# A change to a kernel

A Trainium2 kernel in Tile for eight cores. Each change is traced through the code before it is run; then its result is given, and at the end why.

## The inputs

From the reference program:

~~~python
kernel_name = 'mk_xattn_ffn_d1_seqx_r4_634a4f'
~~~

The reference program's inputs, by name, type and shape, before any split over the cores:

~~~text
x: bfloat16 [8, 256, 512]
ctx_2048: bfloat16 [8, 256, 512]
L0_xattn_time_decay: bfloat16 [512]
L0_xattn_time_first: bfloat16 [512]
L0_ffn_gate_weight: bfloat16 [64, 512]
L0_ffn_Wg: bfloat16 [64, 352, 512]
L0_ffn_Wu: bfloat16 [64, 352, 512]
L0_ffn_Wd: bfloat16 [64, 512, 352]
L0_ffn_Sg: bfloat16 [704, 512]
L0_ffn_Su: bfloat16 [704, 512]
L0_ffn_Sd: bfloat16 [512, 704]
~~~

## The kernel

This version passes the check below.

~~~python
import numpy as np
from concourse import mybir
import concourse.bass as bass
from concourse.kernels.custom_comms.mesh import tile_mesh_einops_device
from concourse.libnrt import PhysicalAddress
from concourse.replica_groups import get_dma_mask_from_physical, logical_to_physical_core_id
bf = mybir.dt.bfloat16
f32 = mybir.dt.float32
i32 = mybir.dt.int32
u32 = mybir.dt.uint32
A = mybir.AluOpType
AF = mybir.ActivationFunctionType
AX = mybir.AxisListType
E8 = ("core_a", "core_b", "hbm")
RG = [list(range(8))]
NEG = -1e38
NT = 2048
DUM = 192
WKV_ORDER = (
        "kk1G kk2V kk0G P2V s2V P0V kk3G f2r2A s0G P3V dm2V P1V dr2A f22A f1r0V dm0V f1r2A d22A de2A s3G s1V B2V f2r0A n2a2G "
        "d20A dr0A dm3V f20A de0A dm1V ev2G f12A As2V dr1A d23A ev0G As0V de1A d21A f10A B0V f1r1A n2a0G den2G dn22V ev1V ev3G "
        "ln2A f11A ex2A dr3A f2r1A t10V t12G n2b2G de3A den0V f21A B1V *19 dn20G f1r3A ln0A n2c2G As1V den1V x12V f13A n2b0G ex0A "
        "f2r3A n2a1G B3V dn21V As3V den3V t11G f23A n2c0G ln1A n2b1V x10V t13V ex1A n2c1V x1b2A dn23G n2a3G x1l2V x11G x1b0A "
        "x1b1G mm2P *1 x1l1G n2b3V x1l0V mm0P *1 ln3A ex3A n2c3V x13V mm1P *1 x1b3V x1l3V mm3P "
)
def input_shard_spec():
    return {
        "x": (E8, None, None),
        "ctx_2048": (E8, None, None),
        "L0_ffn_Wg": (E8, None, None),
        "L0_ffn_Wu": (E8, None, None),
        "L0_ffn_Wd": (E8, None, None),
    }
def _const_table():
    r = np.arange(128)
    R, e, h = r // 16, (r // 2) % 8, r % 2
    j = 2 * R + h
    mprev = ((e[:, None] == e[None, :]) & (j[:, None] < j[None, :])).astype(np.float32)
    esel = (e[:, None] == np.arange(8)[None, :]).astype(np.float32)
    cols = np.stack([e * 4096.0, np.where(j == 15, (e + 1) * 4096.0, 0.0), h * 8.0 + R], 1)
    q = np.arange(16)
    p = (q[None, :] % 2) * 96 + r[:, None]
    m191 = (p == 191).astype(np.float32)
    sdum = np.where(m191 > 0, NT + DUM - 1, 0)
    return np.concatenate([mprev, esel, cols, p, m191, sdum, 1 - m191], 1).astype(np.float32)
def kernel(tc, ins, outs):
    nc = tc.nc
    x, ctx = ins["x"], ins["ctx_2048"]
    Wg, Wu, Wd = ins["L0_ffn_Wg"], ins["L0_ffn_Wu"], ins["L0_ffn_Wd"]
    Sg, Su, Sd = ins["L0_ffn_Sg"], ins["L0_ffn_Su"], ins["L0_ffn_Sd"]
    gate, td, tf = ins["L0_ffn_gate_weight"], ins["L0_xattn_time_decay"], ins["L0_xattn_time_first"]
    out = outs[0]
    V, S, G, PE = nc.vector, nc.scalar, nc.gpsimd, nc.tensor
    with (
        tc.tile_pool(name="c", bufs=1) as cp,
        tc.tile_pool(name="w", bufs=1) as wp,
        tc.tile_pool(name="dram", bufs=1, space=bass.MemoryType.DRAM) as dp,
        tc.tile_pool(name="ps", bufs=1, space=bass.MemoryType.PSUM) as pp,
        tc.tile_pool(name="r", bufs=2) as rp,
    ):
        kpc = tc.tile_pool(name="k", bufs=1)
        kp = kpc.__enter__()
        def ps(tag, bufs, shape, dt=f32):
            return pp.tile(shape, dt, tag=tag, bufs=bufs, name=f"ps{tag}")
        def after(later, earlier):
            tc.add_manual_dep(later if isinstance(later, mybir.Instruction) else later.ins, earlier.ins.name,
                              mybir.DependencyInfo(mybir.DependencyClass.NoSync, mybir.DependencyReason.DATA), reason="queue order")
        def exchange(out_ap, in_ap, stream, behind=None, trail=None, sizes=None, **pattern):
            with tc.collective(replica_groups=RG, shared_outs=[out_ap], sems=1, stream=stream) as cc:
                if behind is not None:
                    after(cc.barrier_signals[0], behind)
                inc = cc.remote_dma_broadcast_einops(out_ap, in_ap, remote_sem=cc.sems[0], sizes=sizes, **pattern)
                if trail is not None:
                    after(cc.triggers[-1], trail)
                cc.wait_inc(cc.sems[0], inc, acquire=[out_ap])
            return cc.triggers[-1]
        class Line:
            def __init__(self):
                self.last = None
            def __call__(self, i):
                if self.last is not None:
                    after(i, self.last)
                self.last = i
                return i
        class Queue:
            gate = last = None
            def group(self):
                self.gate = self.last
            def _put(self, i):
                if self.gate is not None:
                    after(i, self.gate)
                self.last = i
                return i
            def matmul(self, *a, **k):
                return self._put(nc.tensor.matmul(*a, **k))
            def transpose(self, *a, **k):
                return self._put(nc.tensor.transpose(*a, **k))
        PQ = Queue()
        PA = lambda shape, dt=f32: ps("A", 3, shape, dt)
        PT = lambda shape, dt=f32: ps("T", 1, shape, dt)
        PL = lambda shape, dt=f32: ps("L", 2, shape, dt)
        PO = lambda shape, dt=f32: ps("O", 2, shape, dt)
        S.preload_act_table_set("natural_log_exp_and_others")
        xT = cp.tile([128, 4, 256], bf, name="xT")
        vT = cp.tile([128, 4, 256], bf, name="vT")
        gTb = cp.tile([128, 4, 64], bf, name="gTb")
        nc.sync.dma_start_transpose(out=xT[:], in_=x[0, :, :])
        nc.sync.dma_start_transpose(out=vT[:], in_=ctx[0, :, :])
        nc.sync.dma_start_transpose(out=gTb[:], in_=gate[:, :])
        wu8 = cp.tile([8, 128], bf, name="wu8")
        S.dma_start(out=wu8[0:4, :], in_=td.rearrange("(k p) -> k p", p=128))
        S.dma_start(out=wu8[4:8, :], in_=tf.rearrange("(k p) -> k p", p=128))
        tab = nc.inline_tensor(_const_table(), name="xconst")
        NCOL = 128 + 8 + 3 + 64
        ct = cp.tile([128, NCOL], f32, name="ct")
        S.dma_start(out=ct[:], in_=tab[:, :])
        esel, ecol = ct[:, 128:136], ct[:, 136:139]
        pcon, m191, sdum, n191 = (ct[0:96, 139 + 16 * i:155 + 16 * i] for i in range(4))
        ones = cp.tile([128, 128], bf, name="ones")
        V.memset(ones[:], 1.0)
        onem = cp.tile([128, 128], bf, name="onem")
        V.memset(onem[:], 1.0 / 512)
        ident = cp.tile([128, 128], bf, name="ident")
        G.affine_select(out=ident[:], in_=ones[:], compare_op=A.is_equal, fill=0.0, base=0, pattern=[[-1, 128]], channel_multiplier=1)
        triu = cp.tile([128, 128], bf, name="triu")
        G.affine_select(out=triu[:], in_=ones[:], compare_op=A.is_ge, fill=0.0, base=0, pattern=[[1, 128]], channel_multiplier=-1)
        rho = cp.tile([128, 8, 192], f32, name="rho")
        G.iota(rho[:], pattern=[[4096, 8], [1, 192]], base=0, channel_multiplier=0, allow_small_or_imprecise_dtypes=True)
        mprev = cp.tile([128, 128], bf, name="mprev")
        G.tensor_copy(out=mprev[:], in_=ct[:, 0:128])
        eselb = cp.tile([128, 8], bf, name="eselb")
        G.tensor_copy(out=eselb[:], in_=esel)
        epsT = cp.tile([128, 1], f32, name="epsT")
        V.memset(epsT[:], 1e-5)
        yp = dp.tile([NT + DUM, 512], bf, name="yp")
        old = dp.tile([8, 512], bf, name="old")
        hd = dp.tile([NT + DUM, 512], bf, name="hd")
        sgT = wp.tile([128, 4, 704], bf, name="sgT")
        suT = wp.tile([128, 4, 704], bf, name="suT")
        sdT = wp.tile([128, 6, 512], bf, name="sdT")
        nc.sync.dma_start_transpose(out=sgT[:], in_=Sg[:, :])
        nc.sync.dma_start_transpose(out=suT[:], in_=Su[:, :])
        nc.sync.dma_start_transpose(out=sdT[:, 0:5, :], in_=Sd[:, 0:640])
        nc.sync.dma_start_transpose(out=sdT[:, 5:6, :], in_=Sd[:, 576:704])
        wgT = [wp.tile([128, 4, 2, 352], bf, name=f"wg{e}") for e in range(4)]
        wuT = [wp.tile([128, 4, 2, 352], bf, name=f"wu{e}") for e in range(4)]
        wdT = [wp.tile([128, 3, 2, 512], bf, name=f"wd{e}") for e in range(4)]
        load_q = Line()
        def load(send, behind=None):
            i = load_q(send())
            if behind is not None:
                tc.add_manual_dep(i.ins, behind.ins.name, mybir.DependencyInfo(mybir.DependencyClass.Sync, mybir.DependencyReason.DATA), reason="order of the DMA queue")
        def pair(i, parts=1):
            sends = []
            for w, W in ((wgT[i], Wg), (wuT[i], Wu)):
                n = 2 // parts
                for e in range(0, 2, n):
                    sends.append((w[:, :, e:e + n, :], W[2 * i + e:2 * i + e + n].rearrange("e m c -> (e m) c")))
            es = slice(2 * i, 2 * i + 2)
            wd = Wd[es].rearrange("e c m -> (e c) m")
            sends += [(wdT[i][:, 0:2], wd[:, 0:256]), (wdT[i][:, 2:3], wd[:, 224:352])]
            return [(lambda dst=dst, src=src: nc.sync.dma_start_transpose(out=dst.rearrange("p k e m -> p k (e m)"), in_=src)) for dst, src in sends]
        zt = cp.tile([128, 1024], bf, name="zt")
        V.memset(zt[:], 0.0)
        dummy = lambda d: lambda: nc.sync.dma_start(out=d[NT:NT + DUM, :].rearrange("(p k) c -> p (k c)", p=96), in_=zt[0:96, :])
        zero = lambda i: lambda: nc.sync.dma_start(out=yp[i * 256:(i + 1) * 256, :].rearrange("(p k) c -> p (k c)", p=128), in_=zt[:])
        for send in pair(0) + [dummy(hd)] + pair(1)[0:1]:
            load(send)
        vq, sq_, gq, pq = Line(), Line(), Line(), Line()
        kk = kp.tile([128, 4, 256], f32, name="kk")
        xc = kp.tile([128, 4, 256], f32, name="xc")
        sq = kp.tile([128, 4, 256], bf, name="sq")
        rs = kp.tile([128, 256], f32, name="rs")
        mp = PA([128, 256])
        for k in range(4):
            pq(PE.matmul(mp[:], lhsT=onem[:], rhs=xT[:, k, :], start=(k == 0), stop=(k == 3)))
        wups = PL([128, 8], bf)
        pq(PE.transpose(wups[:], wu8[:], ident[0:8, 0:8]))
        wu = cp.tile([128, 8], f32, name="wu")
        nw = cp.tile([128, 4], f32, name="nw")
        nu = cp.tile([128, 4], f32, name="nu")
        gmp = PL([128, 64])
        for k in range(4):
            pq(PE.matmul(gmp[:], lhsT=onem[:], rhs=gTb[:, k, :], start=(k == 0), stop=(k == 3)))
        vp = PA([128, 256])
        for k in range(4):
            vq(V.tensor_tensor(out=xc[:, k, :], in0=xT[:, k, :], in1=mp[:], op=A.subtract))
            sq_(S.activation(out=sq[:, k, :], in_=xc[:, k, :], func=AF.Square))
            pq(PE.matmul(vp[:], lhsT=onem[:], rhs=sq[:, k, :], start=(k == 0), stop=(k == 3)))
        gc = kp.tile([128, 4, 64], f32, name="gc")
        vq(V.tensor_tensor(out=gc[:], in0=gTb[:], in1=gmp[:].unsqueeze(1).to_broadcast([128, 4, 64]), op=A.subtract))
        ghi = cp.tile([128, 4, 64], bf, name="ghi")
        gq(G.tensor_copy(out=ghi[:], in_=gc[:]))
        glo = cp.tile([128, 4, 64], bf, name="glo")
        gq(G.tensor_tensor(out=glo[:], in0=gc[:], in1=ghi[:], op=A.subtract))
        sq_(S.activation(out=wu[:, 4:8], in_=wups[:, 4:8], func=AF.Copy))
        sq_(S.activation(out=nw[:], in_=wups[:, 0:4], func=AF.Exp))
        sq_(S.activation(out=nu[:], in_=wups[:, 4:8], func=AF.Copy, scale=-1.0))
        sq_(S.activation(out=wu[:, 0:4], in_=nw[:], func=AF.Copy, scale=-1.0))
        sq_(S.activation(out=rs[:], in_=vp[:], func=AF.Ln, bias=epsT[:]))
        sq_(S.activation(out=rs[:], in_=rs[:], func=AF.Exp, scale=-0.5))
        Pp = kp.tile([128, 4, 257], f32, name="Pp")
        Ap = kp.tile([128, 4, 257], f32, name="Ap")
        Bp = kp.tile([128, 4, 257], f32, name="Bp")
        G.memset(Pp[:, :, 0:1], NEG)
        G.memset(Ap[:, :, 0:1], 0.0)
        G.memset(Bp[:, :, 0:1], 0.0)
        x1 = kp.tile([128, 4, 256], f32, name="x1")
        x1b = cp.tile([128, 4, 256], bf, name="x1b")
        x1l = kp.tile([128, 4, 256], bf, name="x1l")
        lgp = PA([128, 2, 64])
        mp2 = PA([128, 256])
        names = ("dec", "d2", "e1", "e2", "ev")
        tmps = [{nm: kp.tile([128, 256], f32, name=f"w{nm}{c}")[:] for nm in names} for c in range(4)]
        for c in range(4):
            tmps[c]["s"] = tmps[c]["n2"] = kk[:, c, :]
            tmps[c]["den"] = xc[:, c, :]
        chunks_done = []
        def stage(op, c, eng):
            t = tmps[c]
            nw_c, u_c, nu_c, w_c = nw[:, c:c + 1], wu[:, 4 + c:5 + c], nu[:, c:c + 1], wu[:, c:c + 1]
            P0, A0, B0 = Pp[:, c, 0:256], Ap[:, c, 0:256], Bp[:, c, 0:256]
            vc = vT[:, c, :]
            E = {"V": V, "A": S, "G": G, "P": PE}[eng]
            def relu(out, bias, flip, flip_bias):
                if eng == "A":
                    return S.activation(out=out, in_=t["s"], func=AF.Relu, bias=flip_bias if flip else bias, scale=-1.0 if flip else 1.0)
                return V.tensor_scalar(out=out, in0=t["s"], scalar1=bias, scalar2=0.0, op0=A.add, op1=A.min if flip else A.max)
            def tt(out, a, b, o):
                return E.tensor_tensor(out=out, in0=a, in1=b, op=o)
            def ex(out, a, scale):
                return S.activation(out=out, in_=a, func=AF.Exp, scale=scale)
            if op == "kk":
                return tt(kk[:, c, :], xc[:, c, :], rs[:], A.mult)
            if op == "P":
                return V.tensor_tensor_scan(out=Pp[:, c, 1:257], data0=w_c.to_broadcast([128, 256]), data1=kk[:, c, :], initial=NEG, op0=A.add, op1=A.max)
            if op == "s":
                return tt(t["s"], kk[:, c, :], P0, A.subtract)
            if op == "dr":
                return relu(t["dec"], nw_c, False, None)
            if op == "de":
                return ex(t["dec"], t["dec"], -1.0)
            if op == "dm":
                return E.tensor_scalar(out=t["d2"], in0=t["s"], scalar1=nw_c, scalar2=0.0, op0=A.add, op1=A.min)
            if op == "d2":
                return ex(t["d2"], t["d2"], 1.0)
            if op == "f1r":
                return relu(t["e1"], u_c, False, None)
            if op == "f1":
                return ex(t["e1"], t["e1"], -1.0)
            if op == "f2r":
                t["flip"] = eng == "A"
                return relu(t["e2"], u_c, True, nu_c)
            if op == "f2":
                return ex(t["e2"], t["e2"], -1.0 if t["flip"] else 1.0)
            if op == "B":
                return V.tensor_tensor_scan(out=Bp[:, c, 1:257], data0=t["dec"], data1=t["d2"], initial=0.0, op0=A.mult, op1=A.add)
            if op == "ev":
                return tt(t["ev"], t["d2"], vc, A.mult)
            if op == "As":
                return V.tensor_tensor_scan(out=Ap[:, c, 1:257], data0=t["dec"], data1=t["ev"], initial=0.0, op0=A.mult, op1=A.add)
            if op == "den":
                return tt(t["den"], t["e1"], B0, A.mult)
            if op == "dn2":
                return tt(t["den"], t["den"], t["e2"], A.add)
            if op == "ln":
                return S.activation(out=t["den"], in_=t["den"], func=AF.Ln)
            if op == "ex":
                return ex(t["den"], t["den"], -1.0)
            if op == "n2a":
                return tt(t["n2"], t["e2"], vc, A.mult)
            if op == "t1":
                return tt(t["ev"], t["e1"], A0, A.mult)
            if op == "n2b":
                return tt(t["n2"], t["n2"], t["ev"], A.add)
            if op == "n2c":
                return tt(t["n2"], t["n2"], t["den"], A.mult)
            if op == "x1":
                return tt(x1[:, c, :], t["n2"], xT[:, c, :], A.add)
            if op == "x1b":
                return S.activation(out=x1b[:, c, :], in_=x1[:, c, :], func=AF.Copy) if eng == "A" else E.tensor_copy(out=x1b[:, c, :], in_=x1[:, c, :])
            if op == "x1l":
                return tt(x1l[:, c, :], x1[:, c, :], x1b[:, c, :], A.subtract)
            first, last = not chunks_done, len(chunks_done) == 3
            chunks_done.append(c)
            pq(PE.matmul(mp2[:], lhsT=onem[:], rhs=x1b[:, c, :], start=first, stop=last))
            for a, b in ((x1b, ghi), (x1b, glo), (x1l, ghi)):
                for tt_ in range(2):
                    i = pq(PE.matmul(lgp[:, tt_, :], lhsT=a[:, c, tt_ * 128:(tt_ + 1) * 128], rhs=b[:, c, :],
                                     start=(first and b is ghi and a is x1b and tt_ == 0), stop=(last and a is x1l and tt_ == 1)))
            return i
        lines = {"V": vq, "A": sq_, "G": gq, "P": pq}
        warm_ps = PL([64, 256])
        def warm(n):
            for _ in range(n):
                i = pq(PE.matmul(warm_ps[:], lhsT=ident[:, 0:64], rhs=zt[:, 0:256], start=True, stop=True))
                yield i
        for word in WKV_ORDER.split():
            if word[0] == "*":
                behind = vq.last.ins.name
                for i in warm(int(word[1:])):
                    tc.add_manual_dep(i.ins, behind, mybir.DependencyInfo(mybir.DependencyClass.Sync, mybir.DependencyReason.DATA), reason="in time with the scan")
                continue
            lines[word[-1]](stage(word[:-2], int(word[-2]), word[-1]))
        wkv_pool = gq.last
        xb2 = cp.tile([128, 4, 256], bf, name="xb2")
        vtp = PL([128, 2])
        tps = [PO([128, 512], bf), PT([128, 512], bf)]
        for k in range(4):
            vq(V.tensor_tensor(out=xb2[:, k, :], in0=x1[:, k, :], in1=mp2[:], op=A.subtract))
            sq_(S.activation(out=sq[:, k, :], in_=xb2[:, k, :], func=AF.Square))
        for what, k in (("turn", 0), ("turn", 1), ("var", 0), ("turn", 2), ("var", 1), ("turn", 3), ("var", 2), ("var", 3)):
            for t in range(2):
                if what == "turn":
                    pq(PE.transpose(tps[t][:, k * 128:(k + 1) * 128], xb2[:, k, t * 128:(t + 1) * 128], ident[:]))
                else:
                    pq(PE.matmul(vtp[:, t:t + 1], lhsT=sq[:, k, t * 128:(t + 1) * 128], rhs=onem[:, 0:1], start=(k == 0 and t == 0), stop=(k == 3 and t == 1)))
            if what == "turn" and k < 2:
                for _ in warm(1):
                    pass
        rst = cp.tile([128, 2], f32, name="rst")
        sq_(S.activation(out=rst[:], in_=vtp[:], func=AF.Ln, bias=epsT[:]))
        sq_(S.activation(out=rst[:], in_=rst[:], func=AF.Exp, scale=-0.5))
        PQ.last = pq.last
        shs = {}
        def shared_mm(which, t, half, pool):
            PQ.group()
            ps_ = pool([128, 352])
            for k in range(4):
                PQ.matmul(ps_[:], lhsT=xb2[:, k, t * 128:(t + 1) * 128], rhs=(sgT, suT)[which][:, k, half * 352:(half + 1) * 352], start=(k == 0), stop=(k == 3))
            shs[which, t, half] = ps_
        shared_mm(0, 0, 0, PA)
        shared_mm(1, 0, 0, PA)
        gm = kp.tile([128, 2, 8], f32, name="gm")
        vq(V.tensor_reduce(out=gm[:].rearrange("p t g -> p (t g)"), in_=lgp[:].rearrange("p t (g e) -> p (t g) e", e=8), axis=AX.X, op=A.max))
        g8 = kp.tile([128, 2, 8], f32, name="g8")
        for t in range(2):
            vq(V.max(out=g8[:, t, :], in_=gm[:, t, :]))
        pen = kp.tile([128, 2, 8], f32, name="pen")
        vq(V.tensor_tensor(out=pen[:], in0=gm[:], in1=g8[:, :, 2:3].to_broadcast([128, 2, 8]), op=A.is_ge))
        vq(V.tensor_scalar(out=pen[:], in0=pen[:], scalar1=-1.0, scalar2=1e30, op0=A.add, op1=A.mult))
        ml = kp.tile([128, 2, 64], f32, name="ml")
        vq(V.tensor_tensor(out=ml[:].rearrange("p t (g e) -> p (t g) e", e=8), in0=lgp[:].rearrange("p t (g e) -> p (t g) e", e=8),
                           in1=pen[:].rearrange("p t g -> p (t g)").unsqueeze(2).to_broadcast([128, 16, 8]), op=A.add))
        nb = kp.tile([128, 2], f32, name="nb")
        vq(V.scalar_tensor_tensor(out=nb[:], in0=g8[:, :, 0], scalar=-1.0, in1=rst[:], op0=A.mult, op1=A.mult))
        m8 = kp.tile([128, 2, 8], f32, name="m8")
        for t in range(2):
            vq(V.max(out=m8[:, t, :], in_=ml[:, t, :]))
        sel = kp.tile([128, 2, 64], bf, name="sel")
        vq(V.tensor_tensor(out=sel[:], in0=ml[:], in1=m8[:, :, 5:6].to_broadcast([128, 2, 64]), op=A.is_ge))
        ex = kp.tile([128, 2, 64], f32, name="ex")
        den_s = kp.tile([128, 2], f32, name="den_s")
        for t in range(2):
            sq_(S.activation(out=ex[:, t, :], in_=lgp[:, t, :], func=AF.Exp, scale=rst[:, t:t + 1], bias=nb[:, t:t + 1], accum_out=den_s[:, t:t + 1]))
        htok = cp.tile([128, 2, 512], bf, name="htok")
        for t in range(2):
            vq(V.tensor_scalar(out=htok[:, t, :], in0=tps[t][:], scalar1=rst[:, t:t + 1], scalar2=None, op0=A.mult))
        vq(V.reciprocal(out=den_s[:], in_=den_s[:]))
        wsel = kp.tile([128, 2, 64], bf, name="wsel")
        for t in range(2):
            vq(V.scalar_tensor_tensor(out=wsel[:, t, :], in0=ex[:, t, :], scalar=den_s[:, t:t + 1], in1=sel[:, t, :], op0=A.mult, op1=A.mult))
        LW = cp.tile([64, 2, 256], bf, name="LW")
        lwp = [PO([64, 256]), warm_ps]
        PQ.group()
        for t in range(2):
            PQ.matmul(lwp[t][:, 0:128], lhsT=sel[:, t, :], rhs=triu[:], start=True, stop=True)
        shared_mm(0, 0, 1, PA)
        PQ.group()
        for t in range(2):
            PQ.matmul(lwp[t][:, 128:256], lhsT=wsel[:, t, :], rhs=ident[:], start=True, stop=True)
        shared_mm(1, 0, 1, PL)
        vq(V.tensor_copy(out=LW[:, 0, :], in_=lwp[0][:]))
        lw_act = S.activation(out=LW[:, 1, :], in_=lwp[1][:], func=AF.Copy)
        X = cp.tile([128, 260], bf, name="X")
        hdv = hd[0:NT, :].rearrange("(k R p) f -> k R p f", R=8, k=2)
        sent = exchange(hdv[0], htok[:, 0, :], "h", behind=wkv_pool, repeat="R p f -> S R p f")
        sent = exchange(X[:, 0:256], LW[:], "w", behind=wkv_pool, trail=sent, rearrange="R (S e) h f -> S (R e h) f")
        sent = exchange(hdv[1], htok[:, 1, :], "g", behind=wkv_pool, trail=sent, repeat="R p f -> S R p f")
        kpc.__exit__(None, None, None)
        lpc = tc.tile_pool(name="late", bufs=1, reuse_waits="tile")
        lt = lpc.__enter__()
        sact = cp.tile([128, 6, 256], bf, name="sact")
        base = cp.tile([128, 2, 512], f32, name="base")
        ats = [rp.tile([128, 704], bf, name="at") for _ in range(2)]
        def shared_gate(t, half):
            sg = rp.tile([128, 352], bf, name="sg")
            after(S.activation(out=sg[:], in_=shs[0, t, half][:], func=AF.Silu, scale=rst[:, t:t + 1]), lw_act)
            V.scalar_tensor_tensor(out=ats[t][:, half * 352:(half + 1) * 352], in0=shs[1, t, half][:], scalar=rst[:, t:t + 1], in1=sg[:], op0=A.mult, op1=A.mult)
        def shared_turn(t):
            PQ.group()
            ps_ = PT([128, 6, 128], bf)
            for c in range(6):
                m0 = c * 128 if c < 5 else 576
                PQ.transpose(ps_[:, c, :], ats[t][:, m0:m0 + 128], ident[:])
            if t == 0:
                V.tensor_copy(out=sact[:, :, 0:128], in_=ps_[:])
            else:
                S.activation(out=sact[:, :, 128:256], in_=ps_[:], func=AF.Copy)
        outs_ps = {}
        def shared_out(t, cs=range(6)):
            PQ.group()
            if 0 in cs:
                outs_ps[t] = PO([128, 512])
            o = outs_ps[t]
            tok = slice(t * 128, (t + 1) * 128)
            for c in cs:
                lo = 64 if c == 5 else 0
                PQ.matmul(o[:], lhsT=sact[lo:128, c, tok], rhs=sdT[lo:128, c, :], start=(c == 0), stop=False)
            if 5 in cs:
                for k in range(4):
                    PQ.matmul(o[:, k * 128:(k + 1) * 128], lhsT=x1b[:, k, tok], rhs=ident[:], start=False, stop=(k == 3))
                S.activation(out=base[:, t, :], in_=o[:], func=AF.Copy)
        shared_gate(0, 0)
        shared_gate(0, 1)
        shared_mm(0, 1, 0, PA)
        shared_mm(1, 1, 0, PA)
        shared_gate(1, 0)
        shared_turn(0)
        shared_mm(0, 1, 1, PA)
        cnt = cp.tile([128, 1], f32, name="cnt")
        V.tensor_copy(out=cnt[:], in_=X[:, 127:128])
        cps = PL([128, 16])
        PQ.group()
        PQ.matmul(cps[:, 0:1], lhsT=mprev[:], rhs=X[:, 127:128], start=True, stop=True)
        PQ.matmul(cps[:, 8:16], lhsT=X[:, 127:128].to_broadcast([128, 128]), rhs=eselb[:], start=True, stop=True)
        shared_mm(1, 1, 1, PA)
        shared_gate(1, 1)
        ab = cp.tile([128, 2], f32, name="ab")
        V.tensor_tensor(out=ab[:, 0:1], in0=cps[:, 0:1], in1=ecol[:, 0:1], op=A.add)
        V.tensor_scalar(out=ab[:, 1:2], in0=ab[:, 0:1], scalar1=cnt[:], scalar2=ecol[:, 1:2], op0=A.add, op1=A.max)
        nem = cp.tile([128, 8], f32, name="nem")
        V.tensor_scalar(out=nem[:], in0=cps[:, 8:16], scalar1=-1.0, scalar2=191.0, op0=A.add, op1=A.max)
        V.scalar_tensor_tensor(out=rho[:, :, 191], in0=nem[:], scalar=-191.0, in1=rho[:, :, 191], op0=A.add, op1=A.add)
        V.tensor_scalar(out=X[:, 256:257], in0=cps[:, 0:1], scalar1=-1.0, scalar2=None, op0=A.mult)
        V.scalar_tensor_tensor(out=X[:, 257:258], in0=cps[:, 0:1], scalar=-1.0, in1=X[:, 256:257], op0=A.mult, op1=A.subtract)
        G.tensor_copy(out=X[:, 258:259], in_=ecol[:, 2:3])
        oh = cp.tile([128, 8, 192], bf, name="oh")
        tokf = cp.tile([96, 16], f32, name="tokf")
        wsl = cp.tile([96, 16], f32, name="wsl")
        pl = cp.tile([96, 16], f32, name="pl")
        idg = cp.tile([96, 16], i32, name="idg")
        ids = cp.tile([96, 16], i32, name="ids")
        tmp = cp.tile([96, 16], f32, name="tmp")
        chain, m01s = [], []
        def finish(steps):
            for _ in steps:
                pass
        def lists(e0, e1, PS=PL):
            es, gs, n = slice(e0, e1), slice(2 * e0, 2 * e1), e1 - e0
            qs = range(2 * e0, 2 * e1)
            ga = rp.tile([128, 2, 192], bf, name="ga")
            first = V.tensor_scalar(out=ga[:, 0:n, :], in0=rho[:, es, :], scalar1=ab[:, 0:1], scalar2=None, op0=A.is_ge)
            if chain:
                after(first, chain[-1])
            chain.append(first)
            hot = V.scalar_tensor_tensor(out=oh[:, es, :], in0=rho[:, es, :], scalar=ab[:, 1:2], in1=ga[:, 0:n, :], op0=A.is_lt, op1=A.mult)
            chain.append(hot)
            if m01s:
                after(hot, m01s[-1])
            yield
            lhs = lambda q: oh[:, q // 2, (q % 2) * 96:(q % 2) * 96 + 96]
            sp = PS([96, 4, 4])
            PQ.group()
            for i, q in enumerate(qs):
                PQ.matmul(sp[:, i, 0:3], lhsT=lhs(q), rhs=X[:, 256:259], start=True, stop=True)
            found = V.scalar_tensor_tensor(out=pl[:, gs], in0=sp[:, 0:2 * n, 0], scalar=1.0, in1=pst[:, gs], op0=A.add, op1=A.add)
            after(found, chain[-1])
            V.tensor_tensor(out=pl[:, gs], in0=pl[:, gs], in1=sp[:, 0:2 * n, 1], op=A.add)
            V.tensor_scalar(out=tokf[:, gs], in0=sp[:, 0:2 * n, 2], scalar1=128.0, scalar2=None, op0=A.mult)
            lps = []
            for q0 in range(2 * e0, 2 * e1, 2):
                if q0 > 2 * e0:
                    yield
                    PQ.group()
                lp = PL([96, 2, 256])
                lw = rp.tile([96, 2, 128], f32, name="lw")
                for i in range(2):
                    PQ.matmul(lp[:, i, :], lhsT=lhs(q0 + i), rhs=X[:, 0:256], start=True, stop=True)
                for i in range(2):
                    qc = slice(q0 + i, q0 + i + 1)
                    j1 = rp.tile([96, 128], bf, name="j1")
                    V.tensor_scalar(out=j1[:], in0=lp[:, i, 0:128], scalar1=pl[:, qc], scalar2=0.0, op0=A.is_lt, op1=A.add, accum_out=tmp[:, qc])
                S.activation(out=lw[:], in_=lp[:, :, 128:256], func=AF.Copy)
                lps.append((q0, lp, lw))
            V.tensor_tensor(out=tokf[:, gs], in0=tokf[:, gs], in1=tmp[:, gs], op=A.add)
            V.scalar_tensor_tensor(out=tmp[:, gs], in0=tokf[:, gs], scalar=float(NT), in1=pcon[:, gs], op0=A.is_ge, op1=A.mult)
            found = V.tensor_tensor(out=idg[:, gs], in0=tokf[:, gs], in1=tmp[:, gs], op=A.add)
            chain.append(found)
            after(V.tensor_tensor(out=tokf[:, gs], in0=tokf[:, gs], in1=tmp[:, gs], op=A.add), found)
            for q0, lp, lw in lps:
                yield
                found = chain[-1]
                for i in range(2):
                    qc = slice(q0 + i, q0 + i + 1)
                    j2 = rp.tile([96, 128], bf, name="j2")
                    weigh = V.scalar_tensor_tensor(out=j2[:], in0=lp[:, i, 0:128], scalar=pl[:, qc], in1=lw[:, i, :], op0=A.is_equal, op1=A.mult, accum_out=wsl[:, qc])
                    after(weigh, found)
                chain.append(weigh)
            V.tensor_tensor(out=wsl[:, gs], in0=wsl[:, gs], in1=m191[:, gs], op=A.max)
            V.tensor_tensor(out=tmp[:, gs], in0=tokf[:, gs], in1=n191[:, gs], op=A.mult)
            V.tensor_tensor(out=ids[:, gs], in0=tmp[:, gs], in1=sdum[:, gs], op=A.add)
            yield
        l0, l1 = lists(0, 1, PO), lists(1, 2, PO)
        next(l0)
        pst = cp.tile([96, 16], f32, name="pst")
        V.tensor_tensor(out=pst[:].rearrange("p (e h) -> p e h", h=2), in0=m191.rearrange("p (e h) -> p e h", h=2),
                        in1=nem[0:96, :].unsqueeze(2).to_broadcast([96, 8, 2]), op=A.mult)
        pst_op = V.tensor_tensor(out=pst[:], in0=pst[:], in1=pcon, op=A.max)
        thr = cp.tile([128, 1], f32, name="thr")
        thr_op = V.tensor_scalar(out=thr[:], in0=cps[:, 0:1], scalar1=-1.0, scalar2=192.0, op0=A.mult, op1=A.add)
        after(pst_op, chain[-1])
        after(thr_op, chain[-1])
        shared_out(0, range(0, 2))
        next(l0)
        next(l1)
        shared_out(0, range(2, 6))
        shared_turn(1)
        next(l1)
        finish(l0)
        finish(l1)
        l23 = lists(2, 4, PT)
        next(l23)
        shared_out(1, range(0, 2))
        next(l23)
        shared_out(1, range(2, 4))
        next(l23)
        gts, bts = {}, {}
        def gather(e, behind=None):
            gts[e] = []
            for q in (2 * e, 2 * e + 1):
                gt = rp.tile([96, 512], bf, name="gt", bufs=8)
                got = G.indirect_dma_start(out=gt[:], out_offset=None, in_=hd[:, :],
                                           in_offset=bass.IndirectOffsetOnAxis(ap=idg[:, q:q + 1].bitcast(u32), axis=0))
                if behind is not None:
                    after(got, behind)
                gts[e].append(gt)
            return got
        def turn(e, behind=None, halves=(0, 1)):
            PQ.group()
            cs = slice(halves[0] * 96, halves[-1] * 96 + 96)
            bt_ps = PT([128, 4, 192], bf)
            for hh in halves:
                for k in range(4):
                    PQ.transpose(bt_ps[:, k, hh * 96:(hh + 1) * 96], gts[e][hh][:, k * 128:(k + 1) * 128], ident[0:96, 0:96])
            if e not in bts:
                bts[e] = rp.tile([128, 4, 192], bf, name="bt")
            if 1 <= e <= 4 or e == 0 and halves == (0,):
                S.activation(out=bts[e][:, :, cs], in_=bt_ps[:, :, cs], func=AF.Copy)
                return
            copy = V.tensor_copy(out=bts[e][:, :, cs], in_=bt_ps[:, :, cs])
            if behind is not None:
                after(copy, behind)
            chain.append(copy)
        def up(e, halves=(0, 1), between=None):
            wg, wu_ = (w[e // 2][:, :, e % 2, :] for w in (wgT, wuT))
            bt, n = bts[e], 96 * len(halves)
            cs = slice(halves[0] * 96, halves[0] * 96 + n)
            act, sgl = (rp.tile([128, 3, 192], bf, name=name)[:, :, 0:n] for name in ("act", "sgl"))
            PQ.group()
            g01, u01, gu2 = PA([128, 2, n]), PA([128, 2, n]), PA([128, 2, n])
            for dst, wt in ((g01, wg), (u01, wu_)):
                for c in range(2):
                    for k in range(4):
                        PQ.matmul(dst[:, c, :], lhsT=wt[:, k, c * 128:(c + 1) * 128], rhs=bt[:, k, cs], start=(k == 0), stop=(k == 3))
            S.activation(out=sgl[:, 0:2, :], in_=g01[:], func=AF.Silu)
            m01s.append(V.tensor_tensor(out=act[:, 0:2, :], in0=u01[:], in1=sgl[:, 0:2, :], op=A.mult))
            if between is not None:
                between()
                PQ.group()
            for i, wt in enumerate((wg, wu_)):
                for k in range(4):
                    PQ.matmul(gu2[:, i, :], lhsT=wt[:, k, 224:352], rhs=bt[:, k, cs], start=(k == 0), stop=(k == 3))
            S.activation(out=sgl[:, 2, :], in_=gu2[:, 0, :], func=AF.Silu)
            gated = V.tensor_tensor(out=act[:, 2, :], in0=gu2[:, 1, :], in1=sgl[:, 2, :], op=A.mult)
            for hh in halves:
                acts[e, hh] = (act, (hh - halves[0]) * 96)
            return gated
        def down(e, hh):
            wd = wdT[e // 2][:, :, e % 2, :]
            q = 2 * e + hh
            act, h0 = acts.pop((e, hh))
            hs = slice(h0, h0 + 96)
            ot = rp.tile([96, 512], bf, name="ot", bufs=6)
            ca = 512 if e < 6 else 288
            for cs, pool in ((slice(0, ca), PO), (slice(ca, 512), PL)):
                if cs.start == 512:
                    continue
                o = pool([96, 512])
                PQ.group()
                PQ.matmul(o[:, cs], lhsT=act[:, 0, hs], rhs=wd[:, 0, cs], start=True, stop=False)
                PQ.matmul(o[:, cs], lhsT=act[0:96, 1, hs], rhs=wd[0:96, 1, cs], start=False, stop=False)
                PQ.matmul(o[:, cs], lhsT=act[:, 2, hs], rhs=wd[:, 2, cs], start=False, stop=True)
                if cs.start == 0:
                    S.activation(out=ot[:, cs], in_=o[:, cs], func=AF.Copy, scale=wsl[:, q:q + 1])
                else:
                    V.tensor_scalar(out=ot[:, cs], in0=o[:, cs], scalar1=wsl[:, q:q + 1], scalar2=None, op0=A.mult)
                yield
            if hh == 1:
                nc.sync.dma_start(out=old[e:e + 1, :], in_=ot[95:96, :])
            sc = G.indirect_dma_start(out=yp[:, :], out_offset=bass.IndirectOffsetOnAxis(ap=ids[:, q:q + 1].bitcast(u32), axis=0),
                                      in_=ot[:], in_offset=None, compute_op=A.add)
            if hh == 1:
                tc.declare_no_dep(sc.ins, scs[2 * e].ins, reason="the two halves of one expert's slots hold distinct rows")
            for p in (scs[2 * e - 2:2 * e] if e else ()):
                tc.add_manual_dep(sc.ins, p.ins.name, mybir.DependencyInfo(mybir.DependencyClass.Sync, mybir.DependencyReason.DATA),
                                  reason="the experts' rows add up one expert after the other")
            scs.append(sc)
            PQ.group()
        acts, scs = {}, []
        every = [lt.tile([128, 7, 256], bf, name=f"every{i}") for i in range(4)]
        mark = cp.tile([1, 4], f32, name="mark")
        late_loads = {0: [zero(i) for i in range(4)], 1: [zero(i) for i in range(4, 8)] + [dummy(yp)], 3: pair(1, 2)[2:] + pair(2, 2) + pair(3, 2)}
        marked = None
        for e in range(4):
            got = gather(e, marked)
            marked = G.memset(mark[:, e:e + 1], 0.0)
            after(marked, got)
            for send in late_loads.get(e, ()):
                load(send, marked)
        turn(0, halves=(0,))
        shared_out(1, range(4, 6))
        next(l23)
        turn(0, chain[-1], halves=(1,))
        for e in range(6):
            if e == 0:
                up(0, (0,))
                ls = lists(4, 6)
                next(ls)
            if e == 2:
                ls = lists(6, 8)
                next(ls)
            gated = up(e, (0, 1) if e else (1,))
            if e == 0:
                next(l23)
            if e in (1, 3):
                chain.append(gated)
                finish(ls)
            turn(e + 1, gated)
            if e in (0, 2):
                next(ls)
            if 0 < e < 5:
                gather(e + 3, scs[-1])
            for hh in range(2):
                finish(down(e, hh))
            if e in (0, 2):
                next(ls)
        late = scs[-1]
        for e in (6, 7):
            gated = up(e, (0,))
            if e == 6:
                turn(7, gated)
            early = down(e, 0)
            up(e, (1,), between=lambda: next(early))
            finish(early)
            finish(down(e, 1))
        th = cp.tile([64, 2], f32, name="th")
        exchange(th[:], thr[:], "w", behind=late, sizes={"h": 2, "e": 8}, rearrange="G (S e h) f -> S (G e) (h f)")
        ovf = cp.tile([64, 2, 128], bf, name="ovf")
        for t in range(2):
            V.scalar_tensor_tensor(out=ovf[:, t, :], in0=LW[:, t, 0:128], scalar=th[:, t:t + 1], in1=LW[:, t, 128:256], op0=A.is_ge, op1=A.mult)
        ypv = yp[0:NT, :].rearrange("(k S p) (h c) -> k h S p c", S=8, k=2, h=2)
        ov = out.rearrange("r (k p) (h c) -> k h p r c", p=128, h=2)
        ol = cp.tile([64, 512], bf, name="ol")
        ys = [lt.tile([128, 8, 256], bf, name=f"ys{i}") for i in range(4)]
        idle_ps = PA([128, 512])
        PQ.group()
        for _ in range(22):
            PQ.matmul(idle_ps[:], lhsT=ident[:], rhs=zt[:, 0:512], start=True, stop=True)
        PQ.group()
        fin = [cp.tile([128, 256], bf, name=f"fin{i}") for i in range(4)]
        with tc.collective(replica_groups=RG, shared_outs=[ol[:]] + [t[:] for t in ys + every], sems=10, stream="y") as cc:
            after(cc.barrier_signals[0], late)
            part, done, home, sent = cc.sems[0:4], cc.sems[4], cc.sems[5:9], cc.sems[9]
            def send(i):
                return cc.remote_dma_broadcast_einops(ys[i][:], ypv[i // 2, i % 2], remote_sem=part[i], local_sem=done, rearrange="R S p c -> S p R c")
            inc_ol = cc.remote_dma_broadcast_einops(ol[:], old[:, :], remote_sem=part[0], local_sem=done, repeat="R e c -> S (R e) c")
            incs = [send(i) for i in range(3)]
            for i in range(4):
                if i == 1:
                    incs.append(send(3))
                if i == 0:
                    cc.wait_inc(part[0], inc_ol + incs[0], acquire=[ol[:], ys[0][:]])
                else:
                    cc.wait_inc(part[i], incs[i], acquire=[ys[i][:]])
                t, h = i // 2, i % 2
                cs = slice(h * 256, (h + 1) * 256)
                o = PO([128, 256])
                for r in range(8):
                    PQ.matmul(o[:], lhsT=ident[:], rhs=ys[i][:, r, :], start=(r == 0), stop=False)
                PQ.matmul(o[:], lhsT=ovf[:, t, :], rhs=ol[:, cs], start=False, stop=True)
                V.tensor_tensor(out=fin[i][:], in0=o[:], in1=base[:, t, cs], op=A.add)
                for arm in tc.SwitchCoreId([mybir.EngineType.Pool]):
                    me = arm.logical % 8
                    phys = lambda r: logical_to_physical_core_id(arm.logical - me + r, arm.node_id_4)
                    root = phys(0)
                    pa = PhysicalAddress.from_phys(root, node_id=arm.node_id_4)
                    if me:
                        mask = get_dma_mask_from_physical(arm.pa.phys, root)
                        cc.remote_dma(every[i][:, me - 1, :], fin[i][:], remote_sem=home[i], local_sem=sent, pid=pa.pnc, routing_id=pa.rid,
                                      dma_engine_mask=mask)
                        if i == 3:
                            cc.wait_inc(sent, 4 * bin(mask).count("1"), acquire_for_writing=[f[:] for f in fin], block_collective=True)
                    else:
                        n = sum(bin(get_dma_mask_from_physical(phys(r), root)).count("1") for r in range(1, 8))
                        cc.wait_inc(home[i], n, acquire=[every[i][:]])
            cc.wait_inc(done, 5 * nc.gpsimd.remote_dma_broadcast_local_sem_inc, acquire_for_writing=[old[:, :], yp[0:NT, :]], block_collective=True)
        with tc.If(nc.sync.partition_id() == 0):
            own = lambda i: nc.sync.dma_start(out=ov[i // 2, i % 2][:, 0, :], in_=fin[i][:])
            rest = lambda i: nc.sync.dma_start(out=ov[i // 2, i % 2][:, 1:8, :], in_=every[i][:])
            for store, i in ((own, 0), (own, 1), (rest, 0), (own, 2), (rest, 1), (own, 3), (rest, 2), (rest, 3)):
                store(i)
        lpc.__exit__(None, None, None)
~~~

## The check

Each version is built for the chip and then run in the instruction-level simulator with its race detector on. The run must end, and the outputs must be finite and agree with the reference within bounds. A version can fail by a data race, a semaphore race, a deadlock, NaN or inf, wrong values, a read of memory that it has not written, or a refusal by the build. The simulator fills memory that was never written with NaN and refuses most reads of bytes that still belong to an earlier tile. Tile gives a tile its slot at its first write; tiles of one tag take their slots in the order in which the code first writes them, while other ready work may be reordered; a deadlock over slots is found when the kernel is built. The race detector takes semaphore waits and drains, with what follows from them, as order. Queue order serves between TensorE's matmuls and transposes, except in the row-tile case below; on another engine it does not order a compute instruction's write after an earlier compute instruction's read, whatever the distance. It also counts as data races, when nothing orders them, two engines on one PSUM bank and 32-partition quadrant, reads included; two matmuls from different row tiles of one tiling mode into one bank and quadrant; and two Pool instructions in which different Q7 cores both read or both write the same 16 partitions, the cores being counted from each operand's start partition. A wait on an engine's compute instruction covers its earlier compute instructions. Most reads of SBUF or PSUM bytes last written under another tensor's name are refused, padding included.

## Change 1, to the kernel above

~~~diff
--- before.py
+++ after.py
@@ -370,8 +370,9 @@
         for t in range(2):
             PQ.matmul(lwp[t][:, 128:256], lhsT=wsel[:, t, :], rhs=ident[:], start=True, stop=True)
         shared_mm(1, 0, 1, PL)
-        vq(V.tensor_copy(out=LW[:, 0, :], in_=lwp[0][:]))
-        lw_act = S.activation(out=LW[:, 1, :], in_=lwp[1][:], func=AF.Copy)
+        for t in range(2):
+            vq(V.tensor_copy(out=LW[:, t, :], in_=lwp[t][:]))
+        last_exp = sq_.last
         X = cp.tile([128, 260], bf, name="X")
         hdv = hd[0:NT, :].rearrange("(k R p) f -> k R p f", R=8, k=2)
         sent = exchange(hdv[0], htok[:, 0, :], "h", behind=wkv_pool, repeat="R p f -> S R p f")
@@ -385,7 +386,7 @@
         ats = [rp.tile([128, 704], bf, name="at") for _ in range(2)]
         def shared_gate(t, half):
             sg = rp.tile([128, 352], bf, name="sg")
-            after(S.activation(out=sg[:], in_=shs[0, t, half][:], func=AF.Silu, scale=rst[:, t:t + 1]), lw_act)
+            after(S.activation(out=sg[:], in_=shs[0, t, half][:], func=AF.Silu, scale=rst[:, t:t + 1]), last_exp)
             V.scalar_tensor_tensor(out=ats[t][:, half * 352:(half + 1) * 352], in0=shs[1, t, half][:], scalar=rst[:, t:t + 1], in1=sg[:], op0=A.mult, op1=A.mult)
         def shared_turn(t):
             PQ.group()
@@ -393,10 +394,7 @@
             for c in range(6):
                 m0 = c * 128 if c < 5 else 576
                 PQ.transpose(ps_[:, c, :], ats[t][:, m0:m0 + 128], ident[:])
-            if t == 0:
-                V.tensor_copy(out=sact[:, :, 0:128], in_=ps_[:])
-            else:
-                S.activation(out=sact[:, :, 128:256], in_=ps_[:], func=AF.Copy)
+            S.activation(out=sact[:, :, t * 128:(t + 1) * 128], in_=ps_[:], func=AF.Copy)
         outs_ps = {}
         def shared_out(t, cs=range(6)):
             PQ.group()
@@ -417,13 +415,13 @@
         shared_mm(1, 1, 0, PA)
         shared_gate(1, 0)
         shared_turn(0)
-        shared_mm(0, 1, 1, PA)
         cnt = cp.tile([128, 1], f32, name="cnt")
         V.tensor_copy(out=cnt[:], in_=X[:, 127:128])
         cps = PL([128, 16])
         PQ.group()
         PQ.matmul(cps[:, 0:1], lhsT=mprev[:], rhs=X[:, 127:128], start=True, stop=True)
         PQ.matmul(cps[:, 8:16], lhsT=X[:, 127:128].to_broadcast([128, 128]), rhs=eselb[:], start=True, stop=True)
+        shared_mm(0, 1, 1, PA)
         shared_mm(1, 1, 1, PA)
         shared_gate(1, 1)
         ab = cp.tile([128, 2], f32, name="ab")
@@ -511,20 +509,13 @@
         thr_op = V.tensor_scalar(out=thr[:], in0=cps[:, 0:1], scalar1=-1.0, scalar2=192.0, op0=A.mult, op1=A.add)
         after(pst_op, chain[-1])
         after(thr_op, chain[-1])
-        shared_out(0, range(0, 2))
         next(l0)
+        shared_out(0, range(0, 3))
         next(l1)
-        shared_out(0, range(2, 6))
+        next(l1)
         shared_turn(1)
-        next(l1)
-        finish(l0)
-        finish(l1)
-        l23 = lists(2, 4, PT)
-        next(l23)
-        shared_out(1, range(0, 2))
-        next(l23)
-        shared_out(1, range(2, 4))
-        next(l23)
+        shared_out(0, range(3, 6))
+        shared_out(1, range(0, 3))
         gts, bts = {}, {}
         def gather(e, behind=None):
             gts[e] = []
@@ -611,39 +602,49 @@
         every = [lt.tile([128, 7, 256], bf, name=f"every{i}") for i in range(4)]
         mark = cp.tile([1, 4], f32, name="mark")
         late_loads = {0: [zero(i) for i in range(4)], 1: [zero(i) for i in range(4, 8)] + [dummy(yp)], 3: pair(1, 2)[2:] + pair(2, 2) + pair(3, 2)}
-        marked = None
-        for e in range(4):
-            got = gather(e, marked)
-            marked = G.memset(mark[:, e:e + 1], 0.0)
-            after(marked, got)
+        marked = [None]
+        def fetch(e):
+            got = gather(e, marked[0])
+            marked[0] = G.memset(mark[:, e:e + 1], 0.0)
+            after(marked[0], got)
             for send in late_loads.get(e, ()):
-                load(send, marked)
+                load(send, marked[0])
+        fetch(0)
+        fetch(1)
         turn(0, halves=(0,))
-        shared_out(1, range(4, 6))
-        next(l23)
+        shared_out(1, range(3, 6))
         turn(0, chain[-1], halves=(1,))
+        l23 = lists(2, 4, PT)
         for e in range(6):
             if e == 0:
                 up(0, (0,))
-                ls = lists(4, 6)
+                next(l23)
+                gated = up(0, (1,))
+                finish(l0)
+                next(l23)
+            else:
+                if e in (1, 3):
+                    ls = lists(e + 3, e + 5)
+                    next(ls)
+                gated = up(e)
+                chain.append(gated)
+                if e == 1:
+                    finish(l23)
+                if e in (2, 4):
+                    finish(ls)
+            turn(e + 1, gated)
+            if e in (1, 3):
                 next(ls)
-            if e == 2:
-                ls = lists(6, 8)
-                next(ls)
-            gated = up(e, (0, 1) if e else (1,))
+            if 1 < e:
+                gather(e + 2, scs[-1])
+            finish(down(e, 0))
             if e == 0:
+                finish(l1)
                 next(l23)
+                fetch(2)
+                fetch(3)
+            finish(down(e, 1))
             if e in (1, 3):
-                chain.append(gated)
-                finish(ls)
-            turn(e + 1, gated)
-            if e in (0, 2):
-                next(ls)
-            if 0 < e < 5:
-                gather(e + 3, scs[-1])
-            for hh in range(2):
-                finish(down(e, hh))
-            if e in (0, 2):
                 next(ls)
         late = scs[-1]
         for e in (6, 7):
~~~

### Trace

1. Hunks in order.
 - LW copies: both halves go to `vq` (V); `lw_act` gives way to `last_exp = sq_.last`. Touches `LW` and `warm_ps` (tag L).
 - `shared_gate`: the Silu is now queued after `last_exp`.
 - `shared_turn`: both copies PSUM T to `sact` run on ACT.
 - `shared_mm(0, 1, 1, PA)` moves behind the `cps` matmuls.
 - The l0/l1/l23 and `shared_out` order changes (tags O, L, T, lw, ga).
 - The gathers become `fetch(e)`, with `marked` a one-item list; 2 and 3 move into trip e=0.
 - The expert loop re-times `lists`, `finish` and `gather(e + 2)`.

2. LW. `lwp = [PO([64, 256]), warm_ps]`; both are [64,256] fp32, 1024 B in one bank. V may read PSUM, with one PSUM input per copy. `LW[:, t, :]` with t = 0, 1 covers the old two writes, and the "w" exchange follows in code. `sq_.last` is the accumulating Exp of t=1, a real instruction with `.ins`, made earlier than every Silu. `lw_act` had no reader except `shared_gate`, which was edited. The data waits on LW come from the tile accesses, not from that name.

3. `shared_turn(0)` on ACT: the source is [128,6,128] bf16 = 1536 B in one bank, a read, so the narrow-write rule for PSUM in the Trainium skill's PSUM page is not touched. The destination is SBUF `sact[:, :, 0:128]`; for t=1 it is 128:256, as before.

4. Moving `shared_mm(0,1,1)`. Tag A order stays shs010, shs110, shs011, shs111. Does the `cps` group in front hold PE on something that needs shs011? `cps` needs `X`, hence LW, `htok` and the exchanges, all made earlier and none reading shs011. `cps` in tag L takes the bank of `warm_ps`, freed by the V copy of step 2. The delay is only time.

5. List steps by hand. For one expert: step 1 is ga and hot; step 2 is sp, lp, lw up to `idg`; step 3 is the two weighs and `ids`. For two experts: 1 hot; 2 sp and first lp; 3 second lp and `idg`; 4 and 5 weighs. `pst` is written before any step 2, since only `next(l0)` step 1 precedes it.

6. Tag O (2 banks), first writes: tps[0], lwp[0], l0.sp, outs0, l1.sp, outs1, then the downs. l1.sp needs a free bank while outs0 is still open (its c=3..5 come later). Is there a cycle? l0.sp is read only by three V ops inside l0's step 2, earlier in code, so l1.sp takes that bank. outs1 first writes in `shared_out(1, range(0, 3))`, after l1.sp's reads in l1's step 2 and after outs0's `base` copy. `down(0,0)` then follows both `base` copies, since `shared_out(1, range(3, 6))` stands before the loop.

7. Accumulation of outs0 is now split at 3 with l1's matmuls between. Those go to sp and lp banks; the PSUM page says the first matmul clears bits only in its own bank, so the partial sum survives. The c=5 slice on partitions 64:128 keeps its neighbours c=4 and the `x1b` matmuls, so the row-tile adjacency is that of the earlier split.

8. Tag L (2 banks): warm_ps, shs101, cps, l0.lp, l1.lp, l23.lp4, l23.lp6, then lists(4,6): sp, lp8, lp10.
 - l0.lp needs shs101, read in `shared_gate(0, 1)`; l1.lp needs cps, last read by `thr_op`. Both are earlier.
 - l23.lp4 is written at the second `next(l23)`, directly after `finish(l0)`, whose weighs free l0.lp. l23.lp6 is at the third, directly after `finish(l1)`.
 - e=1: `finish(l23)` frees lp4 and lp6 before `next(ls)` step 2 puts sp and lp8 there; lp10 takes sp's bank, whose reads are in step 2.
 - e=3: lists(6,8) step 2 comes after `finish(ls)` of e=2.
 - The downs with e<6 have `ca = 512` and skip tag L.
 The same walk holds for `lw` (2 slots), freed by the same weighs.

9. Tag T (1 bank): shared_turn(0), shared_turn(1), turn(0,(0,)), turn(0,(1,)), l23.sp, turn(1), and so on. l23.sp is consumed by V inside its step 2, before `turn(e + 1, gated)`; each turn's copy stands in the turn.

10. Queue edges. Could an `after` point forward? Every `chain[-1]`, `m01s[-1]`, `scs[-1]` and `PQ.gate` names an instruction already made. At `finish(l0)` the weigh sits behind l23's hot, which sits behind the m01 of `up(0, (0,))`: earlier matmuls only. `finish(l1)` sits behind l0's weigh. At e=1 l23's weighs sit behind `gated` of up(1). With steps 6, 8 and 9 no slot wait points forward either.

11. `idg` before each gather. fetch(0), fetch(1): l0 and l1 step 2 done, `next(l1)` being called twice. fetch(2), fetch(3): after the third `next(l23)`, which writes idg[:, 4:8]. gather(4) at e=2: lists(4,6) step 3 ran at the end of e=1. gather(5) at e=3. gather(6) at e=4: step 3 of lists(6,8) ran at the end of e=3; gather(7) at e=5. Turns: turn(4) at e=3 after gather(4) at e=2; turn(5) at 4, turn(6) at 5, turn(7) at e=6 after gather(7). `gt` has 8 slots; gather(4) reuses expert 0's, read by turn(0).

12. `wsl` and `ids` before each down. Expert 0: `finish(l0)` before `down(0,0)`. Expert 1: `finish(l1)` at e=0. Experts 2 and 3: `finish(l23)` at e=1. 4 and 5: e=2. 6 and 7: e=4. No column is read unwritten.

13. Loads. The zeros of `yp` and `dummy(yp)` go out with fetch(0) and fetch(1), before `down(0,0)` scatters. Late weights go out with fetch(3) inside e=0, before up(2) reads wgT[1]/wuT[1]; up(0) and up(1) use pair(0). `declare_no_dep(sc.ins, scs[2 * e].ins` still finds `down(e,0)`'s scatter, and earlier experts' scatters keep their Sync edges. Gathers between the two scatters read `hd`, not `yp`.

14. `act`/`sgl` (2 slots): up(0,(0,)) and up(0,(1,)) fill both; up(1) waits for `down(0,0)`, made earlier. `bt` is alike: turn(2) at e=1 reuses bts[0], read in up(0).

15. Weighing: no unwritten read, forward edge or slot cycle appears. The riskiest new access is l23's lp4 and lp6 in tag L while l0 and l1 keep theirs open; `finish(l0)` and `finish(l1)` directly before those `next(l23)` calls close it. The forecast is a pass; what risk remains is a slot deadlock.

Verdict before the run: it passes the check (chance of passing: 84 in 100).

### Result

The version passed the check.

## Why change 1 passed

A near version deadlocked:

~~~text
concourse.bass_interp.DeadlockException: Deadlock detected!
Tile psL_808 (needed by I-810, InstMatmult from kernel.py::95) is waiting for a slot of tag 'L' of pool 'ps' (bufs=2); all of that tag's slots are held by psL_609, psL_779.
If the tiles on a line above must be live at the same time, raise bufs= for their tag or give some of them another tag.
Core 0, ins I-811, InstMatmult from kernel.py::95 deadlocked waiting for instruction I-810, InstMatmult from kernel.py::95 to start in instruction I-811
Core 0, ins I-813, InstTensorScalarPtr from kernel.py::481 deadlocked waiting for instruction I-811, InstMatmult from kernel.py::95 to complete in instruction I-813
[cut]
~~~

From that version to this one:

~~~diff
--- before.py
+++ after.py
@@ -630,5 +630,4 @@
                 chain.append(gated)
                 if e == 1:
-                    finish(l1)
                     finish(l23)
                 if e in (2, 4):
@@ -641,4 +640,5 @@
             finish(down(e, 0))
             if e == 0:
+                finish(l1)
                 next(l23)
                 fetch(2)
~~~

Tag L has two banks (`PL = lambda shape, dt=f32: ps("L", 2, shape, dt)`). At the third `next(l23)` the second list bank `lp` of `lists(2, 4, PT)` needs a slot while l1's `lp` and l23's first `lp` are live, each released only by its own list's weighs. `finish(l1)` directly before that call puts l1's weighs behind `chain[-1]`, there l0's last weigh, which can already run, so a bank comes free.

The near version called `finish(l1)` at e=1 instead, after `chain.append(gated)`. Its weighs then stood behind `gated` of `up(1)`. That needs up(1)'s matmuls, and `PQ.group()` keeps those behind the earlier groups, the waiting list matmuls included. Those wait for the slot, and the slot waits for the weighs: a cycle.

The message says so: `psL_808` waits for tag 'L', held by `psL_609` and `psL_779`. It does not name their roles; they are likely l1's `lp` and l23's first. I-813, a tensor-scalar that is likely the `j1` count on the new bank, waits for matmul I-811.

The rule that the tiles of one tag take their slots in code order is stated in the check; the queue edges are read from the code, and the printed message names the slot wait. The kernel before the change ran `finish(l0)` and `finish(l1)` before it made `l23`.

The trace in hindsight. The forecast was right. Step 8 decided it: it set `finish(l0)` before the second `next(l23)` and `finish(l1)` before the third, and step 10 gave the edge that makes this work, "`finish(l1)` sits behind l0's weigh". Both recount correctly, since no `chain` entry falls between l0's last weigh and that call. Step 8's tag L list leaves out `vtp`, which comes between `warm_ps` and the bank of `shared_mm(1, 0, 1, PL)`; the walk is unchanged by it. No step rested on left-out lines. Step 15's remaining doubt, a slot deadlock, is settled for this build by the pass, and the near version shows the doubt was aimed at the right tag. A chip run: not run.

To carry over. When a generator's closing steps are moved later, list the live tiles of its PSUM tag at each next first write, and check that the step which frees a slot is not queued, through `chain[-1]` or a `PQ` gate, behind the matmul that needs it.
